# Pre-layernorm causal attention and quantised gated feed-forward block, hand-placed semaphores

A Trainium2 kernel in raw Bass, and a series of changes to it. Each change is traced through the code, then its result is given.

The kernel runs one transformer block over four batches of 512 tokens, with one instruction stream per engine and semaphores written by hand. The vector engine normalises each batch into `xn`. The tensor engine transposes and projects it to queries, keys and values, and the SP queue copies each head's keys into `k_alone`. Attention runs in 16 units per batch (four head groups by four query tiles): scores go through a ring of three PSUM slots to `probs`, the vector and scalar engines do the softmax there, and a DMA transpose feeds `probsT` to the value products. After the output projection and residual, a second layernorm feeds the gate, up and down products. `kernel` permutes the rows of `w_qkv` by a fold of 16, and the first layernorms store `xn` in that same folded column order.

## The reference

~~~python
import numpy as np
import jax
import jax.numpy as jnp
def _softmax(x, axis=-1):
    return jax.nn.softmax(x, axis=axis)
def _gelu(x):
    return jax.nn.gelu(x, approximate=True)
def _silu(x):
    return jax.nn.silu(x)
def _sigmoid(x):
    return jax.nn.sigmoid(x)
def _layernorm(x, axis=-1, eps=1e-05):
    m = jnp.mean(x, axis=axis, keepdims=True)
    v = jnp.var(x, axis=axis, keepdims=True)
    return (x - m) / jnp.sqrt(v + eps)
def _scatter_add(tgt, idx, src, axis=0):
    return tgt.at[idx].add(src)
def _segment_sum(src, seg, n):
    return jax.ops.segment_sum(src, seg, n)
kernel_name = 'mk_seq_preln_d1_jaxref_r8_b5dda9'
def setup_inputs(seed: int=0):
    np.random.seed(seed)
    _w = jnp.asarray
    def _L0_attn_setup():
        import jax, jax.numpy as jnp
        import numpy as np
        B, S, D = (2, 256, 256)
        H = 16
        HD = D // H
        key = jax.random.key(seed)
        k1, k2, k3, k4, k5 = jax.random.split(key, 5)
        x = jax.random.normal(k1, (B, S, D), dtype=jnp.bfloat16)
        W_qkv = (jax.random.normal(k2, (D, 3 * D), dtype=jnp.float32) * (1.0 / np.sqrt(D))).astype(jnp.bfloat16)
        b_qkv = (jax.random.normal(k3, (3 * D,), dtype=jnp.float32) * 0.02).astype(jnp.bfloat16)
        W_out = (jax.random.normal(k4, (D, D), dtype=jnp.float32) * (1.0 / np.sqrt(D))).astype(jnp.bfloat16)
        b_out = (jax.random.normal(k5, (D,), dtype=jnp.float32) * 0.02).astype(jnp.bfloat16)
        return {'x': x, 'W_qkv': W_qkv, 'b_qkv': b_qkv, 'W_out': W_out, 'b_out': b_out}
    _L0_attn_in = _L0_attn_setup()
    def _L0_ffn_setup():
        import jax, jax.numpy as jnp
        import numpy as np
        DIM = 256
        HID = 704
        ZERO_POINT = 128.0
        def _qlinear(x, wq, scale):
            W = (wq.astype(jnp.float32) - ZERO_POINT) * scale[:, None]
            return jnp.einsum('bsd,hd->bsh', x, W)
        key = jax.random.key(seed)
        ks = jax.random.split(key, 7)
        B, S = (4, 256)
        sg = jax.random.uniform(ks[1], (HID,)) * (0.02 / np.sqrt(DIM)) + 0.0001
        su = jax.random.uniform(ks[3], (HID,)) * (0.02 / np.sqrt(DIM)) + 0.0001
        sd = jax.random.uniform(ks[5], (DIM,)) * (0.02 / np.sqrt(HID)) + 0.0001
        return {'x': jax.random.normal(ks[0], (B, S, DIM), dtype=jnp.float32), 'wq_gate': jax.random.randint(ks[2], (HID, DIM), 0, 32, dtype=jnp.int32), 's_gate': sg, 'wq_up': jax.random.randint(ks[4], (HID, DIM), 0, 32, dtype=jnp.int32), 's_up': su, 'wq_down': jax.random.randint(ks[6], (DIM, HID), 0, 32, dtype=jnp.int32), 's_down': sd}
    _L0_ffn_in = _L0_ffn_setup()
    _d = {'L0_attn_x': _L0_attn_in['x'], 'L0_attn_W_qkv': _L0_attn_in['W_qkv'], 'L0_attn_b_qkv': _L0_attn_in['b_qkv'], 'L0_attn_W_out': _L0_attn_in['W_out'], 'L0_attn_b_out': _L0_attn_in['b_out'], 'L0_ffn_wq_gate': _L0_ffn_in['wq_gate'], 'L0_ffn_s_gate': _L0_ffn_in['s_gate'], 'L0_ffn_wq_up': _L0_ffn_in['wq_up'], 'L0_ffn_s_up': _L0_ffn_in['s_up'], 'L0_ffn_wq_down': _L0_ffn_in['wq_down'], 'L0_ffn_s_down': _L0_ffn_in['s_down']}
    _x0 = _d['L0_attn_x']
    _d['L0_attn_x'] = jax.random.normal(jax.random.fold_in(jax.random.key(seed), 1), (4, 512, 256), dtype=_x0.dtype)
    del _x0
    return _d
def reference(L0_attn_x, L0_attn_W_qkv, L0_attn_b_qkv, L0_attn_W_out, L0_attn_b_out, L0_ffn_wq_gate, L0_ffn_s_gate, L0_ffn_wq_up, L0_ffn_s_up, L0_ffn_wq_down, L0_ffn_s_down):
    def _L0_attn_ref(x, W_qkv, b_qkv, W_out, b_out):
        import jax, jax.numpy as jnp
        import numpy as np
        B, S, D = (2, 256, 256)
        H = 16
        HD = D // H
        n_batch, n_tokens, _ = x.shape
        qkv = x @ W_qkv + b_qkv
        q, k, v = jnp.split(qkv, 3, axis=-1)
        q_h = q.reshape(n_batch, n_tokens, H, HD).transpose(0, 2, 1, 3)
        k_h = k.reshape(n_batch, n_tokens, H, HD).transpose(0, 2, 1, 3)
        v_h = v.reshape(n_batch, n_tokens, H, HD).transpose(0, 2, 1, 3)
        scale = jnp.asarray(np.sqrt(HD), dtype=x.dtype)
        coef = jnp.einsum('bhqd,bhkd->bhqk', q_h, k_h) / scale
        causal = jnp.tril(jnp.ones((n_tokens, n_tokens), dtype=bool))
        coef = jnp.where(causal[None, None], coef, jnp.asarray(-jnp.inf, dtype=coef.dtype))
        attn = jax.nn.softmax(coef, axis=-1)
        att_h = jnp.einsum('bhqk,bhkd->bhqd', attn, v_h)
        att = att_h.transpose(0, 2, 1, 3).reshape(n_batch, n_tokens, D)
        return att @ W_out + b_out
    def _L0_ffn_ref(x, wq_gate, s_gate, wq_up, s_up, wq_down, s_down):
        import jax, jax.numpy as jnp
        import numpy as np
        DIM = 256
        HID = 704
        ZERO_POINT = 128.0
        def _qlinear(x, wq, scale):
            W = (wq.astype(jnp.float32) - ZERO_POINT) * scale[:, None]
            return jnp.einsum('bsd,hd->bsh', x, W)
        gate = _qlinear(x, wq_gate, s_gate)
        gate = jax.nn.silu(gate)
        up = _qlinear(x, wq_up, s_up)
        return _qlinear(gate * up, wq_down, s_down)
    x = L0_attn_x
    x = x + _L0_attn_ref(_layernorm(x, axis=-1), L0_attn_W_qkv, L0_attn_b_qkv, L0_attn_W_out, L0_attn_b_out)
    x = x + _L0_ffn_ref(_layernorm(x, axis=-1), L0_ffn_wq_gate, L0_ffn_s_gate, L0_ffn_wq_up, L0_ffn_s_up, L0_ffn_wq_down, L0_ffn_s_down)
    return x
_drawn_inputs = setup_inputs
def setup_inputs(seed=0):
    import zlib
    import numpy as np
    out = dict(_drawn_inputs(seed))
    spreads = {}
    factors = {'L0_attn_b_out': 2.936, 'L0_ffn_s_gate': 8.0, 'L0_ffn_s_up': 8.0, 'L0_ffn_s_down': 8.0}
    for name, (base, spread) in spreads.items():
        noise = np.random.default_rng([zlib.crc32(name.encode()), seed]).standard_normal(out[name].shape)
        drawn = base * np.exp(spread * noise) if base else spread * noise
        out[name] = jnp.asarray(drawn.astype(out[name].dtype))
    for name, factor in factors.items():
        out[name] = (out[name] * factor).astype(out[name].dtype)
    return out
~~~

## The kernel

This version passes the check below.

~~~python
import concourse.bass as bass
from concourse import mybir
from contextlib import ExitStack
def preln_attention_ffn(nc, x, w_qkv, b_qk, b_v, w_out, b_out, wq_gate, wq_up, wq_down, s_gate, s_gate_rest,
                        s_up, s_up_rest, s_down, out):
    f32, bf16, i32 = mybir.dt.float32, mybir.dt.bfloat16, mybir.dt.int32
    ALU, ACT, AX = mybir.AluOpType, mybir.ActivationFunctionType, mybir.AxisListType
    B, S, D = x.shape
    H = 16
    HD = D // H
    HID = wq_gate.shape[1]
    P = 128
    KT = D // P
    QT = S // P
    GH = 4
    G = H // GH
    U = G * QT
    HT = (HID + P - 1) // P
    HP = [min(P, HID - P * i) for i in range(HT)]
    ZERO_POINT = 128.0
    EPS = 1e-5
    SCALE = float(HD) ** -0.5
    MASKED = -1.0e30
    FOLD = 16
    PARTS = 3
    HALVES = [[(0, 4, 4)], [(0, 4, 2)], [(0, 2, 1), (2, 2, 1)], [(0, 2, 1), (2, 2, 1)]]
    FIRST_HALF = [0, 1, 2, 4]
    NGH = 6
    NH = G * NGH
    RING = 3
    AHEAD = 2 * QT
    COLS = [GH * P * (qt + 1) for qt in range(QT)]
    COL0 = [sum(COLS[:qt]) for qt in range(QT)]
    XQ = 4
    PJ = 7
    PA = 5
    KEY_LOADS = 16 * GH
    FFN_LOADS = 16 * 9
    ATTN_LOADS = 16 * 4
    LAG_PV = 5
    LAG_SUM = 2
    LAG_OUT = 6
    LAG_EXP = 1
    with ExitStack() as ctx:
        def sb(name, shape, dt):
            return ctx.enter_context(nc.sbuf_tensor(name, shape, dt))
        def pb(name, shape, dt):
            return ctx.enter_context(nc.psum_tensor(name, shape, dt))
        def sem(name):
            return ctx.enter_context(nc.semaphore(name))
        x_sb = sb("x_sb", [P, B * QT, D], bf16)
        xn = sb("xn", [P, B * QT, D], bf16)
        wqkv = sb("wqkv", [P, KT, 3 * D], bf16)
        wout = sb("wout", [P, KT, D], bf16)
        bias_qk = sb("bias_qk", [P, 4], bf16)
        bias_v = sb("bias_v", [P, D], bf16)
        bias_out = sb("bias_out", [P, D], bf16)
        sdown = sb("sdown", [P, D], f32)
        sgate = sb("sgate", [P, HT], f32)
        sup = sb("sup", [P, HT], f32)
        ident = sb("ident", [P, P], bf16)
        mask = sb("mask", [P, GH, P], bf16)
        half = sb("half", [P, QT], f32)
        stats = sb("stats", [P, QT, 6], f32)
        meanvar = sb("meanvar", [P, QT, 2], f32)
        mean_r = sb("mean_r", [P, QT], bf16)
        var_r = sb("var_r", [P, QT], bf16)
        veps = sb("veps", [P, QT], bf16)
        dev = sb("dev", [P, QT], bf16)
        rdev = sb("rdev", [P, QT], f32)
        centred = sb("centred", [P, QT, D], bf16)
        xnT = sb("xnT", [P, KT, S], bf16)
        q_dense = sb("q_dense", [P, 2, B * S], bf16)
        k_dense = sb("k_dense", [P, 2, B * S], bf16)
        k_alone = sb("k_alone", [P, H, S], bf16)
        v_all = sb("v_all", [P, B * QT, D], bf16)
        probs = sb("probs", [P, 2, sum(COLS)], bf16)
        probsT = sb("probsT", [P, 2, sum(COLS) // P, P], bf16)
        top = sb("top", [P, AHEAD, GH], bf16)
        total = sb("total", [P, AHEAD, GH], bf16)
        rtotal = sb("rtotal", [P, AHEAD, GH], f32)
        o_all = sb("o_all", [P, B * QT, D], bf16)
        oT = sb("oT", [P, KT, S], bf16)
        p_sb = sb("p_sb", [P, QT, D], bf16)
        wg_i = sb("wg_i", [P, KT, HID], i32)
        wu_i = sb("wu_i", [P, KT, HID], i32)
        wd_i = sb("wd_i", [P, HT, D], i32)
        wg = sb("wg", [P, PARTS, KT, HID], bf16)
        wu = sb("wu", [P, PARTS, KT, HID], bf16)
        wd = sb("wd", [P, HT, D], f32)
        silu = sb("silu", [P, 2, S], f32)
        hid = sb("hid", [P, HT, S], f32)
        y_sb = sb("y_sb", [P, QT, D], f32)
        y_out = sb("y_out", [P, QT, D], f32)
        ps_s = pb("ps_s", [P, RING, 2, S], f32)
        ps_o = pb("ps_o", [P, 2, S], f32)
        ps_t = ps_o[:, 0, :].bitcast(bf16)
        in_x0 = sem("in_x0")
        in_x = sem("in_x")
        in_w = sem("in_w")
        in_attn = sem("in_attn")
        in_ffn = sem("in_ffn")
        in_keys = [sem(f"in_keys{g}") for g in range(G)]
        blank = sem("blank")
        consts = sem("consts")
        zeroed = sem("zeroed")
        ln_stat = sem("ln_stat")
        ln_var = sem("ln_var")
        ln_round = sem("ln_round")
        ln_eps = sem("ln_eps")
        ln_dev = sem("ln_dev")
        ln_recip = sem("ln_recip")
        ln_centred = sem("ln_centred")
        ln_done = sem("ln_done")
        proj_ready = sem("proj_ready")
        proj_out = sem("proj_out")
        v_out = sem("v_out")
        v_ready = sem("v_ready")
        qk_ready = sem("qk_ready")
        scores_ready = sem("scores_ready")
        scores_out = sem("scores_out")
        top_done = sem("top_done")
        diff_ready = sem("diff_ready")
        exp_done = sem("exp_done")
        total_done = sem("total_done")
        recip_done = sem("recip_done")
        probs_ready = sem("probs_ready")
        in_probsT = [sem(f"in_probsT{i}") for i in range(XQ)]
        unit_done = sem("unit_done")
        o_out = sem("o_out")
        mix_ready = sem("mix_ready")
        oT_out = sem("oT_out")
        p_out = sem("p_out")
        p_biased = sem("p_biased")
        x1_ready = sem("x1_ready")
        w_step = sem("w_step")
        w_whole = sem("w_whole")
        xT_ready = sem("xT_ready")
        xT_out = sem("xT_out")
        gu_ready = sem("gu_ready")
        silu_done = sem("silu_done")
        hid_ready = sem("hid_ready")
        y_ready = sem("y_ready")
        y_read = sem("y_read")
        y_done = sem("y_done")
        y_out_free = sem("y_out_free")
        stored = sem("stored")
        passed = sem("passed")
        def wait(eng, sem, value):
            if not isinstance(value, int) or value > 0:
                eng.wait_ge(sem, value)
        def wait_apart(eng, sem, value):
            if not isinstance(value, int) or value > 0:
                eng.wait_ge(sem, value)
                eng.sem_inc(passed, 1)
        def in_turns(eng, lag, turn):
            def place(b, t, first, last):
                def at(back):
                    i = t - back
                    if (first and i < 0) or (last and i >= U):
                        return None
                    return b + i // U, i % U
                return at
            for t in range(lag):
                turn(place(0, t, True, False))
            with eng.Fori(0, B - 1) as b:
                for t in range(lag, lag + U):
                    turn(place(b, t, False, False))
            for t in range(lag, lag + U):
                turn(place(B - 1, t, False, True))
        def unit_cols(u):
            qt = u % QT
            return probs[:, (u // QT) % 2, COL0[qt]:COL0[qt] + COLS[qt]]
        def unit_heads(u):
            return unit_cols(u).rearrange("p (h k) -> p h k", h=GH)
        def tile_of(buf, b, t):
            return buf[:, bass.ds(QT * b + t, 1), :].rearrange("p a d -> p (a d)")
        block = ctx.enter_context(nc.Block())
        @block.sync
        def _(sp):
            def load_keys(b, g):
                t, r = divmod(g * GH * HD, P)
                wait_apart(sp, qk_ready, 4 * b + 2 * t + 2)
                for j in range(GH):
                    rows = slice(r + HD * j, r + HD * (j + 1))
                    sp.dma_start(k_alone[rows, GH * g + j, :],
                                 k_dense[rows, t, bass.ds(S * b, S)]).then_inc(in_keys[g], 16)
            def transpose_probs(b, u):
                qt = u % QT
                c = COL0[qt] // P
                wait_apart(sp, unit_done, U * b + u + 1 - XQ + AHEAD)
                wait_apart(sp, probs_ready, U * b + u + 1)
                sp.dma_start_transpose(out=probsT[:, (u // QT) % 2, c:c + COLS[qt] // P, :],
                                       in_=unit_cols(u)).then_inc(in_probsT[u % XQ], 16)
            xv = x.rearrange("b (t p) d -> p (b t) d", p=P)
            sp.dma_start(x_sb[:, 0:QT, :], xv[:, 0:QT, :]).then_inc(in_x0, 16)
            sp.dma_start(wqkv[:, :, :], w_qkv.rearrange("(k p) n -> p k n", p=P)).then_inc(in_w, 16)
            sp.dma_start(x_sb[:, QT:B * QT, :], xv[:, QT:B * QT, :]).then_inc(in_x, 16)
            sp.dma_start(wout[:, :, :], w_out.rearrange("(k p) n -> p k n", p=P)).then_inc(in_attn, 16)
            for dst, src in ((wg_i, wq_gate), (wu_i, wq_up)):
                sp.dma_start(dst[:, :, :], src.rearrange("(k p) h -> p k h", p=P)).then_inc(in_ffn, 16)
            sp.dma_start(wd_i[:, 0:HT - 1, :],
                         wq_down[0:P * (HT - 1), :].rearrange("(t p) d -> p t d", p=P)).then_inc(in_ffn, 16)
            sp.dma_start(wd_i[0:HP[-1], HT - 1, :], wq_down[P * (HT - 1):HID, :]).then_inc(in_ffn, 16)
            sp.wait_ge(zeroed, 1)
            for g in range(G):
                load_keys(0, g)
            with sp.Fori(0, B - 1) as b:
                for u in range(U):
                    transpose_probs(b, u)
                    if u % QT == QT - 1:
                        g = u // QT
                        wait_apart(sp, scores_ready, NH * b + NGH * (g + 1))
                        load_keys(b + 1, g)
            for u in range(U):
                transpose_probs(B - 1, u)
            ov = out.rearrange("b (t p) d -> p b t d", p=P)
            sp.sem_inc(y_out_free, 1)
            with sp.Fori(0, B) as c:
                sp.wait_ge(y_done, c + 1)
                sp.dma_start(ov[:, bass.ds(c, 1), :, :].rearrange("p a t d -> p (a t) d"),
                             y_out[:, :, :]).then_inc(stored, 16)
                sp.wait_ge(stored, 16 * (c + 1))
                sp.sem_inc(y_out_free, 1)
        @block.gpsimd
        def _(pool):
            def deviation(k):
                pool.wait_ge(ln_eps, k + 1)
                pool.tensor_tensor(dev[:, :], veps[:, :], half[:, :], ALU.pow).then_inc(ln_dev, 1)
            def bias_values(b):
                pool.wait_ge(v_out, 2 * b + 4)
                v = v_all[:, bass.ds(QT * b, QT), :]
                pool.tensor_tensor(v, v, bias_v[:, :].unsqueeze(1).to_broadcast([P, QT, D]),
                                   ALU.add).then_inc(v_ready, 1)
            pool.memset(half[:, :], 0.5).then_inc(blank, 1)
            pool.memset(ident[:, :], 0.0).then_inc(blank, 1)
            pool.memset(mask[:, :, :], 0.0).then_inc(blank, 1)
            pool.wait_ge(blank, 3)
            pool.affine_select(out=ident[:, :], in_=ident[:, :], compare_op=ALU.not_equal, fill=1.0, base=0,
                               pattern=[[-1, P]], channel_multiplier=1).then_inc(consts, 1)
            pool.affine_select(out=mask[:, :, :], in_=mask[:, :, :], compare_op=ALU.is_ge, fill=MASKED, base=0,
                               pattern=[[0, GH], [-1, P]], channel_multiplier=1).then_inc(consts, 1)
            pool.memset(k_alone[:, :, :].rearrange("p h s -> p (h s)").bitcast(f32), 0.0).then_inc(zeroed, 1)
            deviation(0)
            pool.wait_ge(in_attn, ATTN_LOADS)
            with pool.Fori(0, B - 1) as b:
                deviation(b + 1)
                bias_values(b)
            bias_values(B - 1)
            pool.wait_ge(in_ffn, FFN_LOADS)
            steps = 0
            for src, dst in ((wg_i, wg), (wu_i, wu)):
                rest = src[:, :, :].bitcast(f32)
                pool.tensor_scalar(rest, src[:, :, :], -ZERO_POINT, None, ALU.add).then_inc(w_step, 1)
                steps += 1
                for i in range(PARTS):
                    pool.wait_ge(w_step, steps)
                    pool.tensor_copy(dst[:, i, :, :], rest).then_inc(w_step, 1)
                    steps += 1
                    if i + 1 < PARTS:
                        pool.wait_ge(w_step, steps)
                        pool.tensor_tensor(rest, rest, dst[:, i, :, :], ALU.subtract).then_inc(w_step, 1)
                        steps += 1
            pool.wait_ge(w_step, steps)
            pool.sem_inc(w_whole, 2)
            pool.tensor_scalar(wd[:, 0:HT - 1, :], wd_i[:, 0:HT - 1, :], -ZERO_POINT, None, ALU.add).then_inc(w_whole, 1)
            pool.tensor_scalar(wd[0:HP[-1], HT - 1, :], wd_i[0:HP[-1], HT - 1, :], -ZERO_POINT, None,
                               ALU.add).then_inc(w_whole, 1)
            with pool.Fori(B, 2 * B) as k:
                deviation(k)
        @block.scalar
        def _(act):
            def blocks_out(ready, value, dst, done):
                act.wait_ge(ready, value)
                nc.scalar.copy(dst[:, :, :].rearrange("p k s -> p (k s)"), ps_t).then_inc(done, 1)
            def scores_to_sbuf(b, u):
                qt = u % QT
                w = P * (qt + 1)
                act.wait_ge(unit_done, U * b + u + 1)
                for i, (h0, nh, per_bank) in enumerate(HALVES[qt]):
                    k = FIRST_HALF[qt] + i
                    act.wait_ge(scores_ready, NH * b + NGH * (u // QT) + k + 1)
                    src = ps_s[:, k % RING, 0:nh // per_bank, 0:per_bank * w]
                    dst = unit_cols(u)[:, w * h0:w * (h0 + nh)].rearrange("p (a k) -> p a k", a=nh // per_bank)
                    nc.scalar.copy(dst, src).then_inc(scores_out, 1)
            def exponentials(b, u):
                act.wait_ge(diff_ready, U * b + u + 1)
                nc.scalar.activation(unit_cols(u), unit_cols(u), ACT.Exp, scale=SCALE).then_inc(exp_done, 1)
            def attention_turn(at):
                if at(0):
                    scores_to_sbuf(*at(0))
                if at(LAG_EXP):
                    exponentials(*at(LAG_EXP))
            act.dma_start(bias_qk[:, :], b_qk).then_inc(in_attn, 16)
            act.dma_start(bias_v[:, :], b_v.partition_broadcast(P)).then_inc(in_attn, 16)
            act.dma_start(bias_out[:, :], b_out.partition_broadcast(P)).then_inc(in_attn, 16)
            act.dma_start(sdown[:, :], s_down.partition_broadcast(P)).then_inc(in_ffn, 16)
            for dst, src, rest in ((sgate, s_gate, s_gate_rest), (sup, s_up, s_up_rest)):
                act.dma_start(dst[:, 0:HT - 1], src).then_inc(in_ffn, 16)
                act.dma_start(dst[0:HP[-1], HT - 1:HT], rest).then_inc(in_ffn, 16)
            act.sem_inc(scores_out, RING)
            with act.Fori(0, B) as b:
                blocks_out(proj_ready, PJ * b + 1, xnT, proj_out)
                for j, (dst, t) in enumerate(((q_dense, 0), (k_dense, 0), (q_dense, 1), (k_dense, 1))):
                    act.wait_ge(proj_ready, PJ * b + j + 2)
                    nc.scalar.copy(dst[:, t, bass.ds(S * b, S)],
                                   ps_s[:, j // 2, j % 2, :]).then_inc(proj_out, 1)
            in_turns(act, LAG_EXP, attention_turn)
            with act.Fori(0, B) as b:
                blocks_out(mix_ready, 3 * b + 1, oT, oT_out)
            act.wait_ge(in_ffn, FFN_LOADS)
            with act.Fori(0, B) as c:
                blocks_out(xT_ready, c + 1, xnT, xT_out)
                for t in range(HT):
                    h = HP[t]
                    act.wait_ge(gu_ready, HT * c + t + 1)
                    nc.scalar.activation(silu[0:h, t % 2, :], ps_s[0:h, t % 2, 0, :], ACT.Silu,
                                         scale=sgate[0:h, t:t + 1]).then_inc(silu_done, 1)
        @block.vector
        def _(dve):
            def layernorm(k, b, fold=1):
                wait_apart(dve, ln_done, QT * k)
                for t in range(QT):
                    nc.vector.bn_stats(stats[:, t, :], tile_of(x_sb, b, t)).then_inc(ln_stat, 1)
                wait_apart(dve, ln_stat, QT * (k + 1))
                for t in range(QT):
                    nc.vector.bn_aggr(meanvar[:, t, :], stats[:, t, :]).then_inc(ln_var, 1)
                dve.wait_ge(ln_var, QT * (k + 1))
                nc.vector.tensor_copy(var_r[:, :], meanvar[:, :, 1]).then_inc(ln_round, 1)
                nc.vector.tensor_copy(mean_r[:, :], meanvar[:, :, 0]).then_inc(ln_round, 1)
                dve.wait_ge(ln_round, 2 * (k + 1))
                nc.vector.tensor_scalar(veps[:, :], var_r[:, :], EPS, None, ALU.add).then_inc(ln_eps, 1)
                for t in range(QT):
                    nc.vector.tensor_scalar(centred[:, t, :], tile_of(x_sb, b, t), mean_r[:, t:t + 1], None,
                                            ALU.subtract).then_inc(ln_centred, 1)
                dve.wait_ge(ln_dev, k + 1)
                nc.vector.reciprocal(rdev[:, :], dev[:, :]).then_inc(ln_recip, 1)
                wait_apart(dve, ln_centred, QT * (k + 1))
                dve.wait_ge(ln_recip, k + 1)
                for t in range(QT):
                    nc.vector.tensor_scalar(tile_of(xn, b, t).rearrange("p (r a) -> p r a", r=fold),
                                            centred[:, t, :].rearrange("p (a r) -> p r a", r=fold),
                                            rdev[:, t:t + 1], None, ALU.mult).then_inc(ln_done, 1)
            def bias_queries_keys(b):
                for j, (dst, t, col) in enumerate(((q_dense, 0, 0), (k_dense, 0, 2), (q_dense, 1, 1), (k_dense, 1, 3))):
                    v = dst[:, t, bass.ds(S * b, S)]
                    dve.wait_ge(proj_out, PA * b + j + 2)
                    nc.vector.tensor_scalar(v, v, bias_qk[:, col:col + 1], None, ALU.add).then_inc(qk_ready, 1)
            def values_to_sbuf(b):
                for i in range(2):
                    dve.wait_ge(proj_ready, PJ * b + PA + i + 1)
                    nc.vector.tensor_copy(v_all[:, bass.ds(QT * b + 2 * i, 2), :],
                                          ps_s[:, 2, i, :].rearrange("p (t d) -> p t d", t=2)).then_inc(v_out, 1)
            def subtract_max(b, u):
                n = U * b + u
                k = FIRST_HALF[u % QT] + len(HALVES[u % QT])
                dve.wait_ge(scores_out, RING + NH * b + NGH * (u // QT) + k)
                nc.vector.tensor_reduce(top[:, u % AHEAD, :], unit_heads(u), axis=AX.X, op=ALU.max).then_inc(top_done, 1)
                dve.wait_ge(top_done, n + 1)
                for h in range(GH):
                    v = unit_heads(u)[:, h, :]
                    done = nc.vector.tensor_scalar(v, v, top[:, u % AHEAD, h:h + 1], None, ALU.subtract)
                done.then_inc(diff_ready, 1)
            def divide_by_sum(b, u):
                n = U * b + u
                dve.wait_ge(exp_done, n + 1)
                with nc.allow_low_precision(reason="summed in float32, rounded once, as the reference does"):
                    nc.vector.tensor_reduce(total[:, u % AHEAD, :], unit_heads(u), axis=AX.X,
                                            op=ALU.add).then_inc(total_done, 1)
                dve.wait_ge(total_done, n + 1)
                nc.vector.reciprocal(rtotal[:, u % AHEAD, :], total[:, u % AHEAD, :]).then_inc(recip_done, 1)
                dve.wait_ge(recip_done, n + 1)
                for h in range(GH):
                    v = unit_heads(u)[:, h, :]
                    done = nc.vector.tensor_scalar(v, v, rtotal[:, u % AHEAD, h:h + 1], None, ALU.mult)
                done.then_inc(probs_ready, 1)
            def heads_out(b, u):
                g = u // QT
                w = GH * HD
                dve.wait_ge(unit_done, U * b + u + 1 + AHEAD)
                nc.vector.tensor_copy(o_all[:, bass.ds(QT * b, QT), w * g:w * (g + 1)],
                                      ps_o[:, g % 2, 0:QT * w].rearrange("p (t c) -> p t c", t=QT)).then_inc(o_out, 1)
            def attention_turn(at):
                if at(0):
                    subtract_max(*at(0))
                if at(LAG_SUM):
                    divide_by_sum(*at(LAG_SUM))
                if at(LAG_OUT) and at(LAG_OUT)[1] % QT == QT - 1:
                    heads_out(*at(LAG_OUT))
            def residual(b):
                dve.wait_ge(x1_ready, b + 1)
                for i in range(2):
                    dve.wait_ge(mix_ready, 3 * b + 2 + i)
                    nc.vector.tensor_copy(p_sb[:, 2 * i:2 * i + 2, :],
                                          ps_s[:, 0, i, :].rearrange("p (t d) -> p t d", t=2)).then_inc(p_out, 1)
                dve.wait_ge(p_out, 2 * b + 4)
                nc.vector.tensor_tensor(p_sb[:, :, :], p_sb[:, :, :],
                                        bias_out[:, :].unsqueeze(1).to_broadcast([P, QT, D]), ALU.add).then_inc(p_biased, 1)
                v = x_sb[:, bass.ds(QT * b, QT), :]
                dve.wait_ge(p_biased, b + 1)
                nc.vector.tensor_tensor(v, v, p_sb[:, :, :], ALU.add).then_inc(x1_ready, 1)
            def hidden_tile(c, t):
                h = HP[t]
                dve.wait_ge(silu_done, HT * c + t + 1)
                dve.wait_ge(gu_ready, HT * c + t + 1)
                nc.vector.scalar_tensor_tensor(hid[0:h, t, :], ps_s[0:h, t % 2, 1, :], sup[0:h, t:t + 1],
                                               silu[0:h, t % 2, :], ALU.mult, ALU.mult).then_inc(hid_ready, 1)
            def finish_chunk(c):
                dve.wait_ge(y_ready, c + 1)
                nc.vector.tensor_tensor(y_sb[:, :, :], ps_s[:, 2, :, :].rearrange("p a (t d) -> p (a t) d", t=2),
                                        sdown[:, :].unsqueeze(1).to_broadcast([P, QT, D]), ALU.mult).then_inc(y_read, 1)
                dve.wait_ge(y_read, c + 2)
                dve.wait_ge(y_out_free, c + 1)
                nc.vector.tensor_tensor(y_out[:, :, :], y_sb[:, :, :], x_sb[:, bass.ds(QT * c, QT), :],
                                        ALU.add).then_inc(y_done, 1)
            dve.sem_inc(v_out, 2)
            dve.sem_inc(o_out, 2)
            dve.sem_inc(p_out, 2)
            dve.sem_inc(x1_ready, 1)
            dve.sem_inc(y_read, 1)
            dve.wait_ge(in_x0, 16)
            layernorm(0, 0, FOLD)
            dve.wait_ge(in_attn, ATTN_LOADS)
            dve.wait_ge(in_x, 16)
            with dve.Fori(0, B - 1) as b:
                layernorm(b + 1, b + 1, FOLD)
                bias_queries_keys(b)
                values_to_sbuf(b)
            bias_queries_keys(B - 1)
            values_to_sbuf(B - 1)
            in_turns(dve, LAG_OUT, attention_turn)
            with dve.Fori(0, B) as b:
                residual(b)
                dve.wait_ge(x1_ready, b + 2)
                layernorm(b + B, b)
            dve.wait_ge(in_ffn, FFN_LOADS)
            hidden_tile(0, 0)
            hidden_tile(0, 1)
            with dve.Fori(0, B - 1) as c:
                for t in range(HT):
                    hidden_tile(c + (t + 2) // HT, (t + 2) % HT)
                finish_chunk(c)
            for t in range(2, HT):
                hidden_tile(B - 1, t)
            finish_chunk(B - 1)
        @block.tensor
        def _(pe):
            def transpose_blocks(src, b, ready):
                for k in range(KT):
                    for t in range(QT):
                        done = nc.tensor.transpose(ps_t[:, S * k + P * t:S * k + P * (t + 1)],
                                                   tile_of(src, b, t)[:, P * k:P * k + P], ident[:, :])
                done.then_inc(ready, 1)
            def rows_times(bank, lhsT, rhs, i):
                for a in range(2):
                    t = 2 * i + a
                    for k in range(KT):
                        done = nc.tensor.matmul(bank[:, D * a:D * a + D], lhsT[:, k, P * t:P * t + P], rhs(k),
                                                start=(k == 0), stop=(k == KT - 1))
                return done
            def project(b):
                pe.wait_ge(ln_done, QT * (b + 1))
                transpose_blocks(xn, b, proj_ready)
                pe.wait_ge(proj_out, PA * b + 1)
                for j, col in enumerate((0, D, P, D + P)):
                    for k in range(KT):
                        done = nc.tensor.matmul(ps_s[:, j // 2, j % 2, :], wqkv[:, k, col:col + P], xnT[:, k, :],
                                                start=(k == 0), stop=(k == KT - 1))
                    done.then_inc(proj_ready, 1)
                for i in range(2):
                    pe.wait_ge(v_out, 2 * b + i + 1)
                    rows_times(ps_s[:, 2, i, :], xnT, lambda k: wqkv[:, k, 2 * D:3 * D], i).then_inc(proj_ready, 1)
            def scores(b, u):
                g, qt = divmod(u, QT)
                w = P * (qt + 1)
                if qt == 0:
                    pe.wait_ge(in_keys[g], KEY_LOADS * (b + 1))
                for i, (h0, nh, per_bank) in enumerate(HALVES[qt]):
                    k = FIRST_HALF[qt] + i
                    pe.wait_ge(scores_out, NH * b + NGH * g + k + 1)
                    if qt == 0:
                        nc.tensor.matmul(ps_s[:, k % RING, 0, :], ident[:, :],
                                         mask[:, :, :].rearrange("p h k -> p (h k)"), start=True, stop=False)
                    for j in range(nh):
                        a, c = divmod(j, per_bank)
                        bank = ps_s[:, k % RING, a, :]
                        h = GH * g + h0 + j
                        done = nc.tensor.matmul(bank[:, w * c:w * (c + 1)],
                                                q_dense[:, h // 8, bass.ds(S * b + P * qt, P)], k_alone[:, h, 0:w],
                                                start=(qt > 0), stop=(qt == 0 and j == nh - 1))
                        if qt > 0:
                            done = nc.tensor.matmul(bank[:, w * (c + 1) - P:w * (c + 1)], ident[:, :], mask[:, 0, :],
                                                    start=False, stop=True)
                    done.then_inc(scores_ready, 1)
            def head_products(b, u):
                g, qt = divmod(u, QT)
                pe.wait_ge(in_probsT[u % XQ], 16 * (U // XQ * b + u // XQ + 1))
                if qt == 0:
                    pe.wait_ge(o_out, G * b + g + 1)
                for h in range(GH):
                    c = GH * HD * qt + HD * h
                    for kb in range(qt + 1):
                        block = COL0[qt] // P + (qt + 1) * h + kb
                        v = tile_of(v_all, b, kb)
                        f = HD * (GH * g + h)
                        done = nc.tensor.matmul(ps_o[:, g % 2, c:c + HD], probsT[:, g % 2, block, :], v[:, f:f + HD],
                                                start=(kb == 0), stop=(kb == qt))
                done.then_inc(unit_done, 1)
            def attention_turn(at):
                if at(0):
                    scores(*at(0))
                if at(LAG_PV):
                    head_products(*at(LAG_PV))
            def project_out(b):
                transpose_blocks(o_all, b, mix_ready)
                pe.wait_ge(oT_out, b + 1)
                for i in range(2):
                    pe.wait_ge(p_out, 2 * b + i + 1)
                    rows_times(ps_s[:, 0, i, :], oT, lambda k: wout[:, k, :], i).then_inc(mix_ready, 1)
            pe.sem_inc(unit_done, AHEAD)
            pe.wait_ge(consts, 2)
            pe.wait_ge(in_w, 16)
            with pe.Fori(0, B) as b:
                project(b)
            pe.wait_ge(qk_ready, 4 * B)
            pe.wait_ge(v_out, 2 * B + 2)
            pe.wait_ge(v_ready, B)
            in_turns(pe, LAG_PV, attention_turn)
            pe.wait_ge(scores_out, NH * B + RING)
            pe.wait_ge(o_out, G * B + 2)
            pe.wait_ge(in_attn, ATTN_LOADS)
            with pe.Fori(0, B) as b:
                project_out(b)
            def gate_up(c, t):
                h = HP[t]
                for i, w in enumerate((wg, wu)):
                    for n in range(PARTS * KT):
                        done = nc.tensor.matmul(ps_s[0:h, t % 2, i, :], w[:, n // KT, n % KT, P * t:P * t + h],
                                                xnT[:, n % KT, :], start=(n == 0), stop=(n == PARTS * KT - 1))
                done.then_inc(gu_ready, 1)
            def down(c, t):
                h = HP[t]
                pe.wait_ge(hid_ready, HT * c + t + 1)
                for q in range(QT):
                    done = nc.tensor.matmul(ps_s[:, 2, q // 2, D * (q % 2):D * (q % 2) + D],
                                            hid[0:h, t, P * q:P * q + P], wd[0:h, t, :],
                                            start=(t == 0 and q % 2 == 0), stop=(t == HT - 1),
                                            skip_group_check=True)
                if t == HT - 1:
                    done.then_inc(y_ready, 1)
            def ffn_input(c):
                transpose_blocks(xn, c, xT_ready)
                pe.wait_ge(xT_out, c + 1)
            pe.wait_ge(ln_done, QT * 2 * B)
            pe.wait_ge(p_out, 2 * B + 2)
            pe.wait_ge(w_whole, 4)
            ffn_input(0)
            gate_up(0, 0)
            gate_up(0, 1)
            with pe.Fori(0, B - 1) as c:
                for t in range(HT):
                    if t == HT - 2:
                        ffn_input(c + 1)
                    pe.wait_ge(hid_ready, HT * c + t + 1)
                    gate_up(c + (t + 2) // HT, (t + 2) % HT)
                    if t == 0:
                        pe.wait_ge(y_read, c + 1)
                    down(c, t)
            for t in range(HT):
                if t + 2 < HT:
                    pe.wait_ge(hid_ready, HT * (B - 1) + t + 1)
                    gate_up(B - 1, t + 2)
                if t == 0:
                    pe.wait_ge(y_read, B)
                down(B - 1, t)
_INS = ["x", "w_qkv", "b_qk", "b_v", "w_out", "b_out", "wq_gate", "wq_up", "wq_down", "s_gate", "s_gate_rest",
        "s_up", "s_up_rest", "s_down"]
def kernel(**inputs):
    import numpy as _np
    import concourse.bacc as _bacc
    from concourse import mybir as _mybir
    from concourse.bass_utils import run_bass_kernel_spmd as _run
    P, FOLD = 128, 16
    given = {name: _np.asarray(a) for name, a in inputs.items()}
    D = given["L0_attn_x"].shape[-1]
    HID = given["L0_ffn_s_gate"].shape[0]
    full = HID // P * P
    b_qkv = given["L0_attn_b_qkv"]
    laid = {
        "x": given["L0_attn_x"],
        "w_qkv": given["L0_attn_W_qkv"].reshape(D // FOLD, FOLD, -1).transpose(1, 0, 2).reshape(D, -1),
        "b_qk": b_qkv[:2 * D].reshape(-1, P).T,
        "b_v": b_qkv[2 * D:],
        "w_out": given["L0_attn_W_out"],
        "b_out": given["L0_attn_b_out"],
        "wq_gate": given["L0_ffn_wq_gate"].T,
        "wq_up": given["L0_ffn_wq_up"].T,
        "wq_down": given["L0_ffn_wq_down"].T,
        "s_gate": given["L0_ffn_s_gate"][:full].reshape(-1, P).T,
        "s_gate_rest": given["L0_ffn_s_gate"][full:].reshape(-1, 1),
        "s_up": given["L0_ffn_s_up"][:full].reshape(-1, P).T,
        "s_up_rest": given["L0_ffn_s_up"][full:].reshape(-1, 1),
        "s_down": given["L0_ffn_s_down"],
    }
    nc = _bacc.Bacc("TRN2", target_bir_lowering=False, num_devices=1)
    arrays, args = {}, []
    for name in _INS:
        a = _np.ascontiguousarray(laid[name])
        arrays[f"in_{name}"] = a
        args.append(nc.dram_tensor(f"in_{name}", a.shape, _mybir.dt.from_np(a.dtype), kind="ExternalInput").ap())
    args.append(nc.dram_tensor("out", given["L0_attn_x"].shape, _mybir.dt.float32, kind="ExternalOutput").ap())
    preln_attention_ffn(nc, *args)
    r = _run(nc, [arrays], core_ids=[0])
    return r.results[0]["out"]
~~~

## The check

Each version is built for the chip and then run in the instruction-level simulator with its race detector on. The run must end, and the outputs must be finite and agree with the reference within bounds. A version can fail by a data race (a PSUM bank conflict among them), a semaphore race, a deadlock, NaN or inf, wrong values, a read of memory that it has not written, or a refusal by the build. The simulator fills memory that was never written with NaN and refuses most reads of bytes that still belong to an earlier tile.

## Change 1, to the kernel above

~~~diff
--- before.py
+++ after.py
@@ -355,7 +355,10 @@
                 n = U * b + u
                 k = FIRST_HALF[u % QT] + len(HALVES[u % QT])
                 dve.wait_ge(scores_out, RING + NH * b + NGH * (u // QT) + k)
-                nc.vector.tensor_reduce(top[:, u % AHEAD, :], unit_heads(u), axis=AX.X, op=ALU.max).then_inc(top_done, 1)
+                for h in range(GH):
+                    v = unit_heads(u)[:, h, :]
+                    done = nc.vector.tensor_scalar(v, v, 1.0, MASKED, ALU.mult, ALU.max, accum_out=top[:, u % AHEAD, h:h + 1])
+                done.then_inc(top_done, 1)
                 dve.wait_ge(top_done, n + 1)
                 for h in range(GH):
                     v = unit_heads(u)[:, h, :]
@@ -364,9 +367,11 @@
             def divide_by_sum(b, u):
                 n = U * b + u
                 dve.wait_ge(exp_done, n + 1)
-                with nc.allow_low_precision(reason="summed in float32, rounded once, as the reference does"):
-                    nc.vector.tensor_reduce(total[:, u % AHEAD, :], unit_heads(u), axis=AX.X,
-                                            op=ALU.add).then_inc(total_done, 1)
+                for h in range(GH):
+                    v = unit_heads(u)[:, h, :]
+                    done = nc.vector.tensor_scalar(v, v, 1.0, 0.0, ALU.mult, ALU.add,
+                                                   accum_out=total[:, u % AHEAD, h:h + 1])
+                done.then_inc(total_done, 1)
                 dve.wait_ge(total_done, n + 1)
                 nc.vector.reciprocal(rtotal[:, u % AHEAD, :], total[:, u % AHEAD, :]).then_inc(recip_done, 1)
                 dve.wait_ge(recip_done, n + 1)
~~~

The change replaces the `tensor_reduce` calls in `subtract_max` and `divide_by_sum` with one in-place `tensor_scalar` per head, whose `accum_out` supplies the maximum or the sum. Two things are to be checked: whether the elementwise result written back to `probs` leaves the values the later steps need, and whether each `accum_out` column of `top` and `total` holds the whole head's reduction before its reader passes `top_done` or `total_done`.

`subtract_max` now writes v × 1.0 back to `v`. The lowest scores are the masked ones, at -1.0e30 rounded to bf16, and times 1.0 they stay at that same bf16 value. `divide_by_sum` writes v × 1.0, which equals v. The subtraction and the scaling by `rtotal` therefore find the numbers they need in `probs`.

Each instruction spans one head, `unit_heads(u)[:, h, :]`, which is 128 × (qt + 1) keys, and fills one column of slot `u % AHEAD`. The increment sits on the fourth instruction, once per unit, and the reader waits for `n + 1`. The vector queue is strict FIFO. The Trainium skill (VectorE: DVE Perf Modes) states that a semaphore removes the stale same-engine read: all four columns have the wait, since the increment on the fourth instruction covers the three before it. `total` follows the same count, with `reciprocal` behind `dve.wait_ge(total_done, n + 1)`, and the sum is formed in FP32 inside the engine. Every column is whole when it is read.

Verdict: it passes the check.

Result: the version passed the check.

## Change 2, to the kernel above

This one passes the check and is taken as given; a later change starts from it.

~~~diff
--- before.py
+++ after.py
@@ -445,11 +445,16 @@
             finish_chunk(B - 1)
         @block.tensor
         def _(pe):
-            def transpose_blocks(src, b, ready):
+            def transpose_blocks(src, b, ready, fold=1):
+                r = fold // KT if fold > 1 else 1
                 for k in range(KT):
                     for t in range(QT):
-                        done = nc.tensor.transpose(ps_t[:, S * k + P * t:S * k + P * (t + 1)],
-                                                   tile_of(src, b, t)[:, P * k:P * k + P], ident[:, :])
+                        tile = tile_of(src, b, t)
+                        if fold > 1:
+                            block = tile.rearrange("p (a r) -> p r a", r=fold)[:, r * k:r * (k + 1), :]
+                        else:
+                            block = tile[:, P * k:P * k + P]
+                        done = nc.tensor.transpose(ps_t[:, S * k + P * t:S * k + P * (t + 1)], block, ident[:, :])
                 done.then_inc(ready, 1)
             def rows_times(bank, lhsT, rhs, i):
                 for a in range(2):
~~~

## Change 3, on top of change 2

~~~diff
--- before.py
+++ after.py
@@ -423,7 +423,7 @@
             dve.wait_ge(in_attn, ATTN_LOADS)
             dve.wait_ge(in_x, 16)
             with dve.Fori(0, B - 1) as b:
-                layernorm(b + 1, b + 1, FOLD)
+                layernorm(b + 1, b + 1)
                 bias_queries_keys(b)
                 values_to_sbuf(b)
             bias_queries_keys(B - 1)
@@ -465,7 +465,7 @@
                 return done
             def project(b):
                 pe.wait_ge(ln_done, QT * (b + 1))
-                transpose_blocks(xn, b, proj_ready)
+                transpose_blocks(xn, b, proj_ready, FOLD)
                 pe.wait_ge(proj_out, PA * b + 1)
                 for j, col in enumerate((0, D, P, D + P)):
                     for k in range(KT):
~~~

The change drops `FOLD` from the `layernorm` call in the vector engine's first loop and passes `FOLD` to `transpose_blocks` in `project`. Two things are to be checked: whether the strided block read from `xn` gives `xnT` rows in the order of the rows of `wqkv`, and whether `xn` has, for every batch that `project` transposes, the column layout which that read assumes.

With `fold` = 16 and `KT` = 2, `r` is 8, and `block` has a partition dim and two free dims: 8 steps of 1, then 16 steps of 16. Position 16r + a reads column 16a + r, and row 16r + a of `wqkv` is original row 16a + r, so the index order suits an unfolded `xn`. The block, however, is the `in_` of `nc.tensor.transpose`, which computes `in.T @ identity`, so it is the stationary operand. That operand is a [K, M] pattern with one free dimension. Two free dims merge only when the outer step equals inner step times inner count, and here 1 stands against 16 × 16 = 256. The 128 columns cannot be walked by a single step, and the build stops in `project` at this operand.

A second fault lies in the layout. `layernorm(0, 0, FOLD)` still stores batch 0 folded, so the strided read would restore its natural column order against folded `wqkv` rows. That would show only in the numbers; building comes before any instruction runs, so the operand is met first.

Verdict: the build refuses it.

Result: the version was refused by the build.

~~~text
AssertionError: matmul: the stationary operand (lhsT) lowers to [[4096, 128], [1, 8], [16, 16]], which must be a [K, M] pattern with exactly one free dimension (got 3 dims including the partition dim); slice or rearrange lhsT so its free dims merge (the compiler back end: "RHS AP can only have one free dimension")
  line 446, in preln_attention_ffn: @block.tensor
  line 529, in _: project(b)
  line 468, in project: transpose_blocks(xn, b, proj_ready, FOLD)
  line 457, in transpose_blocks: done = nc.tensor.transpose(ps_t[:, S * k + P * t:S * k + P * (t + 1)], block, ident[:, :])
~~~

## Change 4, to the kernel above

~~~diff
--- before.py
+++ after.py
@@ -419,7 +419,7 @@
             dve.sem_inc(x1_ready, 1)
             dve.sem_inc(y_read, 1)
             dve.wait_ge(in_x0, 16)
-            layernorm(0, 0, FOLD)
+            layernorm(0, 0)
             dve.wait_ge(in_attn, ATTN_LOADS)
             dve.wait_ge(in_x, 16)
             with dve.Fori(0, B - 1) as b:
~~~

The change calls the first `layernorm`, the one for batch 0, without `FOLD`, so its normalised rows are stored in `xn` with `fold=1`. Two things are to be checked: whether the `rearrange` views of `xn` and `centred` keep matching shapes at `fold=1`, and whether the column order of batch 0 in `xn` agrees with the row order of `wqkv` that `project` multiplies it by.

At `fold=1` the view of `xn`, "p (r a) -> p r a", is 128 × 1 × 256, and the view of `centred`, "p (a r) -> p r a", is 128 × 1 × 256 too. The shapes match, so the instruction builds, and column c of `xn` receives column c of `centred`.

`kernel` lays `w_qkv` out with `reshape(D // FOLD, FOLD, -1).transpose(1, 0, 2)`, so row 16r + a of `wqkv` is original row 16a + r. `project` contracts `xnT` row c with `wqkv` row c for every batch alike. For batch 0, feature 1 now meets original row 16, feature 2 meets row 32, and only the 16 features with a = r meet their own row; the other 240 do not. `layernorm(b + 1, b + 1, FOLD)` keeps batches 1 to 3 in the folded order. All queries, keys and values of batch 0 are sums over mispaired features, its attention output is added to `x_sb`, and the feed-forward part builds on that. Batch 0 of the output has wrong values.

Verdict: it gives wrong values.

Result: the version gave wrong values.

~~~text
output 0 (4, 512, 256): relative error 4.826e-01 (under 2e-2 is asked for); farthest at (0, 399, 210): -78.00857543945312 for -12.619094848632812
~~~
